# Key transposes for the second half of the sequence moved to DMA, layernorm pipeline rescheduled, and the attention-to-FFN hand-over reordered

A Trainium2 kernel in raw Bass for eight cores, reviewed for correctness before it was run.

## The reference

~~~python
import numpy as np
import jax
import jax.numpy as jnp
def _softmax(x, axis=-1):
    return jax.nn.softmax(x, axis=axis)
def _gelu(x):
    return jax.nn.gelu(x, approximate=True)
def _silu(x):
    return jax.nn.silu(x)
def _sigmoid(x):
    return jax.nn.sigmoid(x)
def _layernorm(x, axis=-1, eps=1e-5):
    m = jnp.mean(x, axis=axis, keepdims=True)
    v = jnp.var(x, axis=axis, keepdims=True)
    return (x - m) / jnp.sqrt(v + eps)
def _scatter_add(tgt, idx, src, axis=0):
    return tgt.at[idx].add(src)
def _segment_sum(src, seg, n):
    return jax.ops.segment_sum(src, seg, n)
kernel_name = 'mk_sandwich_d1_jaxref_1024_bdba94'
def setup_inputs(seed: int = 0):
    np.random.seed(seed)
    _w = jnp.asarray
    def _L0_attn_setup():
        import jax, jax.numpy as jnp
        import numpy as np
        B, S, H = (8, 2048, 1024)
        key = jax.random.key(seed)
        k1, k2, k3 = jax.random.split(key, 3)
        x = jax.random.normal(k1, (B, S, H), dtype=jnp.float32)
        W_qkv = jax.random.normal(k2, (3 * H, H), dtype=jnp.float32) / np.sqrt(H)
        W_out = jax.random.normal(k3, (H, H), dtype=jnp.float32) / np.sqrt(H)
        return {'x': x, 'W_qkv': W_qkv, 'W_out': W_out}
    _L0_attn_in = _L0_attn_setup()
    def _L0_ffn_setup():
        import jax, jax.numpy as jnp
        import numpy as np
        NUM_EXPERTS = 8
        TOP_K = 2
        key = jax.random.key(seed)
        ks = jax.random.split(key, 4)
        B, S, H, F = (4, 4096, 1024, 4096)
        x = jax.random.normal(ks[0], (B, S, H), dtype=jnp.float32)
        router_w = jax.random.normal(ks[1], (H, NUM_EXPERTS), dtype=jnp.float32) * 0.02
        w1 = jax.random.normal(ks[2], (H, F), dtype=jnp.float32) * 0.02
        b1 = jnp.zeros((F,), dtype=jnp.float32)
        w2 = jax.random.normal(ks[3], (F, H), dtype=jnp.float32) * 0.02
        b2 = jnp.zeros((H,), dtype=jnp.float32)
        return {'x': x, 'router_w': router_w, 'w1': w1, 'b1': b1, 'w2': w2, 'b2': b2}
    _L0_ffn_in = _L0_ffn_setup()
    _d = {
        "L0_attn_x": _L0_attn_in["x"],
        "L0_attn_W_qkv": _L0_attn_in["W_qkv"],
        "L0_attn_W_out": _L0_attn_in["W_out"],
        "L0_ffn_router_w": _L0_ffn_in["router_w"],
        "L0_ffn_w1": _L0_ffn_in["w1"],
        "L0_ffn_b1": _L0_ffn_in["b1"],
        "L0_ffn_w2": _L0_ffn_in["w2"],
        "L0_ffn_b2": _L0_ffn_in["b2"],
    }
    _x0 = _d["L0_attn_x"]
    _d["L0_attn_x"] = jax.random.normal(jax.random.fold_in(jax.random.key(seed), 1), (4, 4096, 1024), dtype=_x0.dtype)
    del _x0
    return _d
def reference(L0_attn_x, L0_attn_W_qkv, L0_attn_W_out, L0_ffn_router_w, L0_ffn_w1, L0_ffn_b1, L0_ffn_w2, L0_ffn_b2):
    def _L0_attn_ref(x, W_qkv, W_out):
        import jax, jax.numpy as jnp
        import numpy as np
        B, S, H = (8, 2048, 1024)
        h = x.shape[-1]
        scale = 1.0 / np.sqrt(h).astype(np.float32)
        y = jnp.einsum('bsh,oh->bso', x, W_qkv).reshape(*x.shape, 3)
        q, k, v = (y[..., 0], y[..., 1], y[..., 2])
        scores = jnp.einsum('bqh,bkh->bqk', q, k) * scale
        attn = jax.nn.softmax(scores, axis=-1)
        ctx = jnp.einsum('bqk,bkh->bqh', attn, v)
        out = jnp.einsum('bsh,oh->bso', ctx, W_out)
        return out
    def _L0_ffn_ref(x, router_w, w1, b1, w2, b2):
        import jax, jax.numpy as jnp
        import numpy as np
        NUM_EXPERTS = 8
        TOP_K = 2
        B, S, H = x.shape
        xt = x.reshape(-1, H)
        router_logits = jnp.matmul(xt, router_w)
        router_probs = jax.nn.softmax(router_logits, axis=-1)
        top_k_probs, top_k_indices = jax.lax.top_k(router_probs, TOP_K)
        top_k_probs = top_k_probs / jnp.sum(top_k_probs, axis=-1, keepdims=True)
        one_hot = jax.nn.one_hot(top_k_indices, NUM_EXPERTS, dtype=xt.dtype)
        combine = jnp.einsum('tk,tke->te', top_k_probs, one_hot)
        expert_out = jnp.matmul(jax.nn.gelu(jnp.matmul(xt, w1) + b1), w2) + b2
        out = expert_out * jnp.sum(combine, axis=-1, keepdims=True)
        return out.reshape(B, S, H)
    x = L0_attn_x
    x = x + _layernorm(_L0_attn_ref(_layernorm(x, axis=-1), L0_attn_W_qkv, L0_attn_W_out), axis=-1)
    x = x + _layernorm(_L0_ffn_ref(_layernorm(x, axis=-1), L0_ffn_router_w, L0_ffn_w1, L0_ffn_b1, L0_ffn_w2, L0_ffn_b2), axis=-1)
    return x
~~~

## The kernel before

This version passed the check below.

~~~python
import numpy as np
import ml_dtypes
import concourse.bass as bass
import concourse.mybir as mybir
from concourse.bass_utils import run_bass_kernel_spmd
F32 = mybir.dt.float32
BF16 = mybir.dt.bfloat16
AF = mybir.ActivationFunctionType
ALU = mybir.AluOpType
AX = mybir.AxisListType.X
H = 1024
HC = 8
TQ = 2048
NQT = 16
NQG = 4
TKV = 4096
NKT = 32
FF = 4096
NFC = 32
ENGINES = ("sync", "gpsimd", "vector", "scalar", "tensor")
SEM_OF = {"vector": "vS", "scalar": "sS", "tensor": "tS", "gpsimd": "gS"}
RING = {"sync": ("ySy", 16), "gpsimd": ("yGp", 24)}
SEM_NAMES = (["vS", "sS", "tS", "gS"]
             + [f"ySy{i}" for i in range(16)]
             + [f"yGp{i}" for i in range(24)])
class Queues:
    def __init__(self):
        self.items = {e: [] for e in ENGINES}
        self.count = {n: 0 for n in SEM_NAMES}
        self.issued = {"sync": 0, "gpsimd": 0}
    def put(self, eng, fn, after=(), sig=True):
        name = SEM_OF[eng] if sig else None
        if sig:
            self.count[name] += 1
        self.items[eng].append((tuple(t for t in after if t), fn, name, 1))
        return (name, self.count[name]) if sig else None
    def dma(self, eng, fn, after=()):
        base, size = RING[eng]
        k = self.issued[eng]
        self.issued[eng] += 1
        name = f"{base}{k % size}"
        turn = [(name, self.count[name])] if self.count[name] else []
        self.count[name] += 16
        self.items[eng].append((tuple(t for t in after if t) + tuple(turn),
                                fn, name, 16))
        return (name, self.count[name])
    def now(self, eng):
        n = SEM_OF[eng]
        return (n, self.count[n]) if self.count[n] else None
    def emit(self, block, sems):
        for eng in ENGINES:
            def body(e, items=self.items[eng]):
                seen = {}
                for after, fn, name, inc in items:
                    for s, v in after:
                        if v > seen.get(s, 0):
                            e.wait_ge(sems[s], v)
                            seen[s] = v
                    ins = fn(e)
                    if name is not None:
                        ins.then_inc(sems[name], inc)
            getattr(block, eng)(body)
def build_program():
    nc = bass.Bass("TRN2", target_bir_lowering=False)
    def dram(name, shape, dt, kind="ExternalInput"):
        return nc.dram_tensor(name, shape, dt, kind=kind).ap()
    xo = dram("xo", [TQ, H], F32)
    xr = dram("xr", [TQ, H], F32)
    wq = dram("wq", [H, H], F32)
    wk = dram("wk", [H, H], F32)
    wv = dram("wv", [H, H], F32)
    wo = dram("wo", [H, H], F32)
    w1 = dram("w1", [H, FF], F32)
    w2 = dram("w2", [FF, H], F32)
    b1r = dram("b1r", [128, 32], F32)
    b2t = dram("b2t", [128, H], F32)
    rwr = dram("rwr", [128, 64], F32)
    idb = dram("idb", [128, 128], BF16)
    y = dram("y", [TQ, H], F32, "ExternalOutput")
    qs = dram("qs", [NQT, 128, H], BF16, "Internal")
    x2s = dram("x2s", [NQT, 128, H], F32, "Internal")
    xns = dram("xns", [TQ, H], BF16, "Internal")
    Q = Queues()
    V = lambda fn, after=(), sig=True: Q.put("vector", fn, after, sig)
    A = lambda fn, after=(), sig=True: Q.put("scalar", fn, after, sig)
    G = lambda fn, after=(), sig=True: Q.put("gpsimd", fn, after, sig)
    DS = lambda o, i, after=(): Q.dma(
        "sync", lambda e, o=o, i=i: e.dma_start(o, i), after)
    DG = lambda o, i, after=(): Q.dma(
        "gpsimd", lambda e, o=o, i=i: e.dma_start(o, i), after)
    DT = lambda o, i, after=(): Q.dma(
        "sync", lambda e, o=o, i=i: e.dma_start_transpose(o, i), after)
    def MM(o, l, m, first, last, after=(), sig=False):
        return Q.put("tensor", lambda e, o=o, l=l, m=m, f=first, s=last:
                     e.matmul(o, l, m, start=f, stop=s), after, sig)
    def TP(o, i, after=(), sig=False):
        return Q.put("tensor", lambda e, o=o, i=i:
                     e.transpose(o, i, ident[:, :]), after, sig)
    KB = 1024
    arena = nc.alloc_sbuf_tensor("arena", [128, 212800], mybir.dt.uint8)
    base = nc.sbuf_base - 212800
    def at(name, cols, dt, off):
        return nc.alloc_sbuf_tensor_at(name, [128, cols], dt,
                                       offset=base + off)
    R1, R2 = 0, 64 * KB
    T1, T2, AM, BM = 128 * KB, 144 * KB, 160 * KB, 176 * KB
    ST, QT, SM = 192 * KB, 200 * KB, 204 * KB
    xnT = at("xnT", HC * TKV, BF16, R1)
    w1b = at("w1b", HC * FF, BF16, R1)
    xn = at("xn", NKT * H, BF16, R2)
    w2b = at("w2b", NFC * H, BF16, R2)
    wqb = at("wqb", HC * H, BF16, T1)
    wkb = at("wkb", HC * H, BF16, T2)
    wvb = at("wvb", HC * H, BF16, T1)
    wob = at("wob", HC * H, BF16, T2)
    am = at("am", HC * H, BF16, AM)
    bm = at("bm", HC * H, BF16, BM)
    qst = [at(f"qst{n}", 4 * H, BF16, o)
           for n, o in enumerate((ST, BM, BM + 8 * KB))]
    pb = [at(f"pb{p}", TKV, BF16, T1 + p * 8 * KB) for p in range(2)]
    pT = [at(f"pT{p}", NKT * 128, BF16, T2 + p * 8 * KB) for p in range(2)]
    xf = [at(f"xf{p}", H, F32, AM + p * 4 * KB) for p in range(3)]
    xnb = [at(f"xnb{p}", H, BF16, AM + 12 * KB + p * 2 * KB) for p in range(2)]
    ub = [at(f"ub{p}", H, BF16, ST + p * 2 * KB) for p in range(2)]
    uT = [at(f"uT{p}", H, BF16, ST + 4 * KB + p * 2 * KB) for p in range(2)]
    qt = [at(f"qt{p}", H, BF16, QT + p * 2 * KB) for p in range(2)]
    x2T = [at(f"x2T{p}", HC * 512, BF16, T1 + p * 8 * KB) for p in range(2)]
    h1 = [at("h1a", 16 * 512, BF16, T2), at("h1b", 16 * 512, BF16, BM)]
    x2r = [at(f"x2r{p}", H, F32, AM + p * 4 * KB) for p in range(2)]
    yt = [at(f"yt{p}", H, F32, AM + 8 * KB + p * 4 * KB) for p in range(2)]
    b2b = at("b2b", H, F32, ST)
    small = [SM]
    def sm(name, cols, dt=F32):
        t = at(name, cols, dt, small[0])
        small[0] += (cols * (4 if dt is F32 else 2) + 31) // 32 * 32
        assert small[0] <= 212800
        return t
    ident = sm("ident", 128, BF16)
    eps = sm("eps", 1)
    mhalf = sm("mhalf", 1)
    b1f = sm("b1f", 32)
    rwb = sm("rwb", 64, BF16)
    st = sm("st", 4 * 12)
    mva = sm("mva", 2 * NKT)
    rsa = sm("rsa", NKT)
    nma = sm("nma", NKT)
    nmx = sm("nmx", 8)
    lsm = sm("lsm", 8)
    esm = sm("esm", 8)
    cfs = sm("cfs", 8)
    lws = sm("lws", 8)
    nmi = sm("nmi", 2)
    lsu = sm("lsu", 2)
    lin = sm("lin", 2)
    st1 = sm("st1", 2 * 12)
    st2 = sm("st2", 2 * 12)
    mv1 = sm("mv1", 2 * 2)
    mv2 = sm("mv2", 2 * 2)
    rs1 = sm("rs1", 2)
    rs2 = sm("rs2", 2)
    nm1 = sm("nm1", 2)
    nm2 = sm("nm2", 2)
    rl = sm("rl", 32)
    rmx = sm("rmx", 4)
    rex = sm("rex", 32)
    rsu = sm("rsu", 4)
    rt8 = sm("rt8", 32)
    rw4 = sm("rw4", 8)
    sc = sm("sc", 2 * 4)
    s2 = sm("s2", 2 * 4)
    ve = sm("ve", 2)
    sr = sm("sr", 2)
    pAll = nc.alloc_psum_tensor("pAll", [128, 4096], F32)
    bank = [pAll[:, b * 512:(b + 1) * 512] for b in range(8)]
    pair = [pAll[:, b * 1024:(b + 1) * 1024] for b in range(4)]
    tbank = [pAll[:, b * 512:(b + 1) * 512].bitcast(BF16) for b in range(8)]
    t_eps = V(lambda e: e.memset(eps[:, :], 1e-5))
    t_mh = V(lambda e: e.memset(mhalf[:, :], -0.5))
    t_id = DS(ident[:, :], idb[:, :])
    t_b1 = DS(b1f[:, :], b1r[:, :])
    t_q, t_k, t_x = [], [[], []], []
    def fetch_x(t):
        src = xo if t < NQT else xr
        row = (t % NQT) * 128
        t_x.append(DG(xn[:, t * H:(t + 1) * H], src[row:row + 128, :]))
    for c in range(HC):
        row = slice(c * 128, (c + 1) * 128)
        t_q.append(DG(wqb[:, c * H:(c + 1) * H], wq[row, :]))
        t_k[0].append(DG(wkb[:, c * H:c * H + 512], wk[row, 0:512]))
    for c in range(HC):
        row = slice(c * 128, (c + 1) * 128)
        t_k[1].append(DG(wkb[:, c * H + 512:(c + 1) * H], wk[row, 512:H]))
        if c in (2, 5, 7):
            fetch_x(len(t_x))
    for t in range(3, NQT):
        fetch_x(t)
    t_ln = [None] * NKT
    t_rs = {}
    units = [[t] for t in range(8)] + [[t, t + 1] for t in range(8, NKT, 2)]
    def columns(u, buf):
        t = units[u]
        return buf[:, t[0]:t[-1] + 1]
    def moments(u):
        t = units[u]
        return mva[:, 2 * t[0]:2 * t[-1] + 2].rearrange("p (t k) -> p t k",
                                                        k=2)
    def stats_x(u):
        agg = []
        for t in units[u]:
            s = (t % 4) * 12
            xt = xn[:, t * H:(t + 1) * H]
            a = V(lambda e, s=s, xt=xt: e.bn_stats(st[:, s:s + 6],
                                                   xt[:, 0:512]), [t_x[t]])
            b = V(lambda e, s=s, xt=xt: e.bn_stats(st[:, s + 6:s + 12],
                                                   xt[:, 512:1024]))
            agg.append(V(lambda e, s=s, t=t: e.bn_aggr(
                mva[:, 2 * t:2 * t + 2], st[:, s:s + 12]), [a, b]))
        mv, r = moments(u), columns(u, rsa)
        a = A(lambda e: e.activation(r, mv[:, :, 1], AF.Ln, bias=eps[:, 0:1]),
              agg + [t_eps])
        t_rs[u] = A(lambda e: e.activation(r, r, AF.Exp, scale=-0.5), [a])
    def apply_x(u):
        mv, r, m = moments(u), columns(u, rsa), columns(u, nma)
        a = V(lambda e: e.scalar_tensor_tensor(m, mv[:, :, 0], -1.0, r,
                                               ALU.mult, ALU.mult), [t_rs[u]])
        for t in units[u]:
            xt = xn[:, t * H:(t + 1) * H]
            t_ln[t] = V(lambda e, xt=xt, t=t: e.tensor_scalar(
                xt, xt, rsa[:, t:t + 1], nma[:, t:t + 1], ALU.mult, ALU.add),
                [a])
    units_done = [0]
    def norm_next():
        u = units_done[0]
        if u < len(units):
            stats_x(u)
        if 0 < u <= len(units):
            apply_x(u - 1)
        units_done[0] += 1
    t_xT = [None] * NKT
    free = {}
    def transpose_x(t):
        b = 6 + t % 2
        for j in range(HC):
            tok = TP(tbank[b][:, j * 128:(j + 1) * 128],
                     xn[:, t * H + j * 128:t * H + (j + 1) * 128],
                     [t_ln[t], t_id, free[b]] if j == 0 else (), j == HC - 1)
        dst = xnT[:, :].rearrange("p (c t) -> p c t", t=TKV)[
            :, :, t * 128:(t + 1) * 128]
        src = tbank[b].rearrange("p (c t) -> p c t", c=HC)
        t_xT[t] = free[b] = A(lambda e: e.copy(dst, src), [tok])
    t_am = [[None] * HC, [None] * HC]
    def am_part(i, half, c, b, aft):
        return MM(bank[b], wqb[:, c * H + i * 128:c * H + (i + 1) * 128],
                  wkb[:, c * H + half * 512:c * H + (half + 1) * 512],
                  c == 0, c == HC - 1, aft, c == HC - 1)
    def am_out(i, half, b, done):
        o = am[:, i * H + half * 512:i * H + (half + 1) * 512]
        if half == 1 or i % 2 == 0:
            t = A(lambda e: e.mul(o, bank[b], 0.03125), [done])
        else:
            t = V(lambda e: e.tensor_scalar(o, bank[b], 0.03125, None,
                                            ALU.mult), [done])
        t_am[half][i] = free[b] = t
    for c in range(HC):
        for i in range(HC):
            tok = am_part(i, 0, c, i, [t_q[c], t_k[0][c]] if i == 0 else ())
            if c == HC - 1:
                am_out(i, 0, i, tok)
    norm_next()
    norm_next()
    for c in range(HC):
        for i in range(4):
            aft = [t_k[1][c]] if i == 0 else []
            if c == 0:
                aft.append(free[i])
            tok = am_part(i, 1, c, i, aft)
            if c == HC - 1:
                am_out(i, 1, i, tok)
    for i in range(4, HC):
        b = i if i < 6 else i - 6
        for c in range(HC):
            tok = am_part(i, 1, c, b, [free[b]] if c == 0 else ())
        t = i - 4
        if t == 0:
            transpose_x(0)
            norm_next()
            am_out(i, 1, b, tok)
        elif t == 1:
            am_out(i, 1, b, tok)
            transpose_x(1)
            norm_next()
        else:
            am_out(i, 1, b, tok)
            if t == 2:
                norm_next()
            transpose_x(t)
    t_amm = tok
    t_v, t_o = [], []
    for c in range(0, HC, 2):
        t_v.append(DG(
            wvb[:, c * H:(c + 2) * H].rearrange("p (c o) -> p c o", c=2),
            wv[c * 128:(c + 2) * 128, :].rearrange("(c p) o -> p c o", p=128),
            [t_amm]))
        t_o.append(DG(
            wob[:, c * H:(c + 2) * H].rearrange("p (c o) -> p c o", c=2),
            wo[c * 128:(c + 2) * 128, :].rearrange("(c p) o -> p c o", p=128),
            [t_amm]))
    for t in range(NQT, NKT):
        fetch_x(t)
    t_rw = DG(rwb[:, :], rwr[:, :])
    t_qs = [None] * NQT
    rot = [2]
    def next_free():
        b = rot[0] % 6
        rot[0] += 1
        return b
    def project_q(g, j, toks):
        b = next_free()
        for i in range(HC):
            aft = []
            if i == 0:
                aft = [free[b]] + t_xT[4 * g:4 * g + 4]
            if g == 0 and j % 4 == 0:
                aft.append(t_am[j // 4][i])
            tok = MM(bank[b], am[:, i * H + j * 128:i * H + (j + 1) * 128],
                     xnT[:, i * TKV + g * 512:i * TKV + (g + 1) * 512],
                     i == 0, i == HC - 1, aft, i == HC - 1)
        o = qst[g % 3][:, :].rearrange("p (k j t) -> p k j t", k=4,
                                       j=HC)[:, :, j]
        s = bank[b].rearrange("p (k t) -> p k t", k=4)
        war = t_qs[4 * (g - 3)] if g >= 3 else None
        free[b] = A(lambda e: e.copy(o, s), [tok, war])
        toks.append(free[b])
    t_bm = []
    def form_b(n):
        hc, half = n // 2, n % 2
        b = next_free()
        for c in range(HC):
            aft = [free[b]] if c == 0 else []
            if n == 0:
                aft += [t_v[c // 2], t_o[c // 2]]
            tok = MM(bank[b], wvb[:, c * H + hc * 128:c * H + (hc + 1) * 128],
                     wob[:, c * H + half * 512:c * H + (half + 1) * 512],
                     c == 0, c == HC - 1, aft, c == HC - 1)
        o = bm[:, hc * H + half * 512:hc * H + (half + 1) * 512]
        free[b] = V(lambda e: e.tensor_copy(o, bank[b]),
                    [tok, t_qs[4], t_qs[8]])
        t_bm.append(free[b])
    norm_at = {0: (0, 0, 1, 2, 4, 6), 1: (0, 2), 3: (0, 2, 4, 6)}
    for g in range(NQG):
        toks = []
        for j in range(HC):
            for k in norm_at.get(g, ()):
                if k == j:
                    norm_next()
            project_q(g, j, toks)
            if j % 2 == 1:
                transpose_x(4 * (g + 1) + j // 2)
        d = DS(qs[4 * g:4 * g + 4].rearrange("k p f -> p k f"),
               qst[g % 3][:, :].rearrange("p (k f) -> p k f", k=4), toks)
        for k in range(4):
            t_qs[4 * g + k] = d
    for n in range(16):
        if n < 5:
            norm_next()
        form_b(n)
        if n < 12:
            transpose_x(20 + n)
    t_bmm = Q.now("tensor")
    t_qt, t_xf = {}, {}
    t_s, t_exp, t_cf, t_resc, t_pT = {}, {}, {}, {}, {}
    t_ctx, t_ub, t_uT, t_out = {}, {}, {}, {}
    t_x2, t_x2s, t_xnb, t_xns = {}, {}, {}, {}
    t_rstd = {}
    pair_free = {}
    out_free = [free[6], free[7]]
    def load_q(i):
        t_qt[i] = DS(qt[i % 2][:, :], qs[i],
                     [t_qs[i], t_s.get((i - 2, 3))])
    def load_x(i):
        t_xf[i] = DG(xf[i % 3][:, :], xo[i * 128:(i + 1) * 128, :],
                     [t_x2s.get(i - 3), t_xnb.get(i - 3), t_qs[NQT - 1]])
    def scores(i, c):
        p = i % 2
        pr = c % 2
        aft = [t_qt[i]]
        if i == 0:
            aft += t_xT[8 * c:8 * c + 8]
        if i == 0 and c < 2:
            aft += [free[2 * pr], free[2 * pr + 1]]
        else:
            aft.append(pair_free[pr])
        for j in range(HC):
            for hf in range(2):
                k = c * 1024 + hf * 512
                tok = MM(bank[2 * pr + hf], qt[p][:, j * 128:(j + 1) * 128],
                         xnT[:, j * TKV + k:j * TKV + k + 512],
                         j == 0, j == HC - 1,
                         aft if j == 0 and hf == 0 else (),
                         j == HC - 1 and hf == 1)
        t_s[(i, c)] = tok
        n = nmx[:, p * 4 + c:p * 4 + c + 1]
        mx = V(lambda e: e.tensor_reduce(n, pair[pr], AX, ALU.max,
                                         negate=True),
               [tok, t_cf.get(i - 2)])
        o = pb[p][:, c * 1024:(c + 1) * 1024]
        l = lsm[:, p * 4 + c:p * 4 + c + 1]
        pair_free[pr] = t_exp[(i, c)] = A(
            lambda e: e.activation(o, pair[pr], AF.Exp, bias=n, accum_out=l),
            [mx, t_bmm, t_cf.get(i - 2), t_pT.get(i - 2)])
    def softmax_tail(i):
        p = i % 2
        sl = slice(p * 4, p * 4 + 4)
        nm_, l_, e_, c_, w_ = (x[:, sl] for x in (nmx, lsm, esm, cfs, lws))
        mi, su, li = (x[:, p:p + 1] for x in (nmi, lsu, lin))
        a = V(lambda e: e.tensor_reduce(mi, nm_, AX, ALU.min),
              [t_exp[(i, 3)]])
        a = A(lambda e: e.activation(e_, nm_, AF.Exp, bias=mi, scale=-1.0),
              [a])
        a = V(lambda e: e.tensor_tensor(w_, e_, l_, ALU.mult), [a])
        a = V(lambda e: e.reduce_sum(su, w_, axis=AX), [a])
        a = V(lambda e: e.reciprocal(li, su), [a])
        t_cf[i] = V(lambda e: e.tensor_scalar(c_, e_, li, None, ALU.mult),
                    [a])
    def rescale(i):
        p = i % 2
        t_resc[i] = []
        for c in range(4):
            o = pb[p][:, c * 1024:(c + 1) * 1024]
            t_resc[i].append(V(lambda e, o=o, c=c: e.tensor_scalar(
                o, o, cfs[:, p * 4 + c:p * 4 + c + 1], None, ALU.mult),
                [t_cf[i]]))
    def transpose_p(i):
        p = i % 2
        t_pT[i] = DT(pT[p][:, :].rearrange("p (b q) -> p b q", q=128),
                     pb[p][:, :], t_resc[i] + [t_ctx.get(i - 2), t_bmm])
    def context(i):
        p = i % 2
        for kb in range(NKT):
            for hf in range(2):
                aft = []
                if hf == 0 and kb == 0:
                    aft = [t_pT[i], t_ub.get(i - 1)]
                    if i == 0:
                        aft += [free[4], free[5]]
                tok = MM(bank[4 + hf], pT[p][:, kb * 128:(kb + 1) * 128],
                         xn[:, kb * H + hf * 512:kb * H + (hf + 1) * 512],
                         kb == 0, kb == NKT - 1, aft,
                         kb == NKT - 1 and hf == 1)
        t_ctx[i] = tok
    def copy_u(i):
        o = ub[i % 2][:, :]
        t_ub[i] = A(lambda e: e.copy(o, pair[2]),
                    [t_ctx[i], t_uT.get(i - 2), t_qs[NQT - 1]])
    def transpose_u(i):
        p = i % 2
        t_uT[i] = DT(uT[p][:, :].rearrange("p (b q) -> p b q", q=128),
                     ub[p][:, :], [t_ub[i], t_out.get(i - 2)])
    def out_proj(i):
        p = i % 2
        for j in range(HC):
            for hf in range(2):
                aft = []
                if j == 0 and hf == 0:
                    aft = [t_uT[i]] + out_free
                    if i == 0:
                        aft += t_bm
                tok = MM(bank[6 + hf], uT[p][:, j * 128:(j + 1) * 128],
                         bm[:, j * H + hf * 512:j * H + (hf + 1) * 512],
                         j == 0, j == HC - 1, aft, j == HC - 1 and hf == 1)
        t_out[i] = tok
    def norm_small(i, src, stt, mv, rs, nm, after):
        p = i % 2
        s = p * 12
        a = V(lambda e: e.bn_stats(stt[:, s:s + 6], src[:, 0:512]), after)
        b = V(lambda e: e.bn_stats(stt[:, s + 6:s + 12], src[:, 512:1024]))
        a = V(lambda e: e.bn_aggr(mv[:, 2 * p:2 * p + 2], stt[:, s:s + 12]),
              [a, b])
        r = rs[:, p:p + 1]
        a = A(lambda e: e.activation(r, mv[:, 2 * p + 1:2 * p + 2], AF.Ln,
                                     bias=eps[:, 0:1]), [a])
        a = A(lambda e: e.activation(r, r, AF.Exp, scale=-0.5), [a])
        return V(lambda e: e.scalar_tensor_tensor(
            nm[:, p:p + 1], mv[:, 2 * p:2 * p + 1], -1.0, r,
            ALU.mult, ALU.mult), [a])
    def finish_a(i):
        p = i % 2
        x = xf[i % 3][:, :]
        a = norm_small(i, pair[3], st1, mv1, rs1, nm1, [t_out[i]])
        a = A(lambda e: e.activation(x, x, AF.Identity, bias=nm1[:, p:p + 1]),
              [a, t_xf[i]])
        t_x2[i] = V(lambda e: e.scalar_tensor_tensor(
            x, pair[3], rs1[:, p:p + 1], x, ALU.mult, ALU.add), [a])
        out_free[:] = [t_x2[i]]
        t_x2s[i] = DG(x2s[i], x, [t_x2[i]])
    def finish_b(i):
        p = i % 2
        x = xf[i % 3][:, :]
        o = xnb[p][:, :]
        a = norm_small(i, x, st2, mv2, rs2, nm2, [t_x2[i]])
        t_xnb[i] = A(lambda e: e.activation(
            o, x, AF.Identity, bias=nm2[:, p:p + 1], scale=rs2[:, p:p + 1]),
            [a, t_xns.get(i - 2)])
        t_xns[i] = DG(xns[i * 128:(i + 1) * 128, :], o, [t_xnb[i]])
    t_x2T, t_w1, t_w2, t_f1 = {}, [], [], {}
    def load_x2T(g):
        war = [t_pT[NQT - 2 + g]] if g < 2 else [t_f1[(g - 2, NFC - 1)]]
        t_x2T[g] = DT(x2T[g % 2][:, :].rearrange("p (c t) -> p c t", t=512),
                      xns[g * 512:(g + 1) * 512, :],
                      [t_xns[4 * g + k] for k in range(4)] + war)
    def load_w1():
        for n in range(8):
            t_w1.append(DG(
                w1b[:, :].rearrange("p (c f) -> p c f", f=FF)[
                    :, :, n * 512:(n + 1) * 512],
                w1[:, n * 512:(n + 1) * 512].rearrange("(c p) f -> p c f",
                                                       p=128),
                [t_s[(NQT - 1, n // 2)]]
                + ([t_x2T[0]] if n < 2
                   else [t_pT[NQT - 1], t_uT[NQT - 2]])))
    def load_w2():
        for n in range(8):
            t_w2.append(DG(
                w2b[:, n * 4 * H:(n + 1) * 4 * H].rearrange(
                    "p (c o) -> p c o", c=4),
                w2[n * 512:(n + 1) * 512, :].rearrange("(c p) o -> p c o",
                                                       p=128),
                [t_ctx[NQT - 1]]))
    load_q(0)
    load_q(1)
    load_x(0)
    load_x(1)
    for c in range(4):
        scores(0, c)
    softmax_tail(0)
    rescale(0)
    transpose_p(0)
    for i in range(NQT - 1):
        last = i == NQT - 2
        if i >= 1:
            copy_u(i - 1)
            transpose_u(i - 1)
        if last:
            load_x2T(0)
        scores(i + 1, 0)
        scores(i + 1, 1)
        scores(i + 1, 2)
        if i >= 1 and not last:
            out_proj(i - 1)
            finish_a(i - 1)
        scores(i + 1, 3)
        if i + 2 < NQT:
            load_q(i + 2)
        if i >= 1 and not last:
            finish_b(i - 1)
        if i + 2 < NQT:
            load_x(i + 2)
        softmax_tail(i + 1)
        rescale(i + 1)
        context(i)
        transpose_p(i + 1)
    copy_u(NQT - 2)
    transpose_u(NQT - 2)
    load_w1()
    out_proj(NQT - 3)
    finish_a(NQT - 3)
    finish_b(NQT - 3)
    context(NQT - 1)
    load_w2()
    out_proj(NQT - 2)
    finish_a(NQT - 2)
    finish_b(NQT - 2)
    t_h1, t_f2, t_y, t_ys, t_x2r, t_s2 = ({} for _ in range(6))
    f_free = {0: t_exp[(NQT - 1, 2)], 1: t_exp[(NQT - 1, 2)],
              2: t_exp[(NQT - 1, 3)], 3: t_exp[(NQT - 1, 3)]}
    o_free = {}
    t_b2 = None
    slot = [0]
    def next_bank():
        b = slot[0] % 4
        slot[0] += 1
        return b
    def ffn1(g, fc):
        b = next_bank()
        aft = [f_free[b], t_w1[fc // 4], t_x2T[g]]
        for j in range(HC):
            tok = MM(bank[b], w1b[:, j * FF + fc * 128:j * FF + (fc + 1) * 128],
                     x2T[g % 2][:, j * 512:(j + 1) * 512],
                     j == 0, j == HC - 1, aft if j == 0 else (), j == HC - 1)
        t_f1[(g, fc)] = tok
        o = h1[fc // 16][:, (fc % 16) * 512:(fc % 16 + 1) * 512]
        war = [t_ctx[NQT - 1], t_out.get(NQT - 1)] if g == 0 else []
        f_free[b] = t_h1[(g, fc)] = A(
            lambda e: e.activation(o, bank[b], AF.Gelu_apprx_tanh,
                                   bias=b1f[:, fc:fc + 1]),
            [tok, t_b1] + war)
    def router(g):
        q = g % 2
        b = next_bank()
        for k in range(4):
            for j in range(HC):
                tok = MM(bank[b][:, k * 8:(k + 1) * 8],
                         x2T[q][:, j * 512 + k * 128:j * 512 + (k + 1) * 128],
                         rwb[:, j * 8:(j + 1) * 8], j == 0, j == HC - 1,
                         [f_free[b], t_rw] if k == 0 and j == 0 else (),
                         k == 3 and j == HC - 1)
        v4 = lambda x: x.rearrange("p (t k) -> p t k", k=8)
        wide = lambda x: x.unsqueeze(2).to_broadcast([128, 4, 8])
        lg, ex = v4(rl[:, :]), v4(rex[:, :])
        a = V(lambda e: e.tensor_reduce(rmx[:, :], v4(bank[b][:, 0:32]), AX,
                                        ALU.max), [tok, t_s2.get(g - 1)])
        a = V(lambda e: e.tensor_tensor(lg, v4(bank[b][:, 0:32]),
                                        wide(rmx[:, :]), ALU.subtract), [a])
        f_free[b] = a
        a = A(lambda e: e.activation(rex[:, :], rl[:, :], AF.Exp), [a])
        a = V(lambda e: e.tensor_reduce(rsu[:, :], ex, AX, ALU.add), [a])
        a = V(lambda e: e.reciprocal(rsu[:, :], rsu[:, :]), [a])
        a = V(lambda e: e.tensor_tensor(lg, ex, wide(rsu[:, :]), ALU.mult),
              [a])
        tops = []
        for k in range(4):
            tops.append(V(lambda e, k=k: e.max(rt8[:, k * 8:(k + 1) * 8],
                                               rl[:, k * 8:(k + 1) * 8]), [a]))
        t8 = v4(rt8[:, :])
        a = V(lambda e: e.tensor_tensor(rsu[:, :], t8[:, :, 0], t8[:, :, 1],
                                        ALU.add), tops)
        a = V(lambda e: e.reciprocal(rsu[:, :], rsu[:, :]), [a])
        a0 = V(lambda e: e.tensor_tensor(rw4[:, 0:4], t8[:, :, 0], rsu[:, :],
                                         ALU.mult), [a])
        a1 = V(lambda e: e.tensor_tensor(rw4[:, 4:8], t8[:, :, 1], rsu[:, :],
                                         ALU.mult), [a])
        s = sc[:, q * 4:(q + 1) * 4]
        z = s2[:, q * 4:(q + 1) * 4]
        a = V(lambda e: e.tensor_tensor(s, rw4[:, 0:4], rw4[:, 4:8], ALU.add),
              [a0, a1])
        t_s2[g] = V(lambda e: e.tensor_tensor(z, s, s, ALU.mult), [a])
    def ffn2_part(g, k, pr, fc, hf):
        aft = [t_h1[(g, fc)]]
        if g == 0:
            aft.append(t_w2[fc // 4])
        if fc == 0:
            aft.append(o_free.get(pr))
            if pr < 2:
                aft += [f_free[2 * pr], f_free[2 * pr + 1]]
        l = h1[fc // 16][:, (fc % 16) * 512 + k * 128:
                         (fc % 16) * 512 + (k + 1) * 128]
        return MM(bank[2 * pr + hf], l,
                  w2b[:, fc * H + hf * 512:fc * H + (hf + 1) * 512],
                  fc == 0, fc == NFC - 1, aft, fc == NFC - 1)
    def ffn2(g, ks, prs):
        for fc in range(NFC):
            for k, pr in zip(ks, prs):
                for hf in range(2):
                    t_f2[(4 * g + k, hf)] = ffn2_part(g, k, pr, fc, hf)
    def ffn2_by_halves(g, k, pr):
        for hf in range(2):
            for fc in range(NFC):
                t_f2[(4 * g + k, hf)] = ffn2_part(g, k, pr, fc, hf)
    def load_x2r(t):
        war = [t_y.get(t - 2)]
        if t < 2:
            war += [t_x2s[13 + x] for x in range(3)] + [t_xnb[15]]
        t_x2r[t] = DG(x2r[t % 2][:, :], x2s[t], war + [t_x2s[t]])
    def finish_y(g, k, pr, cuts=(0, 1024)):
        t = 4 * g + k
        p = t % 2
        x, o = x2r[p], yt[p]
        parts = [slice(a, b) for a, b in zip(cuts[:-1], cuts[1:])]
        war = [t_x2s[15], t_xns[15], t_xns[14]] if t < 2 else t_ys[t - 2]
        s = p * 12
        st_done = []
        for n, c in enumerate(parts):
            a = V(lambda e, c=c: e.tensor_tensor(
                o[:, c], pair[pr][:, c], b2b[:, c], ALU.add),
                [t_f2[(t, (c.stop - 1) // 512)], t_b2] + war)
            for h in range(c.start // 512, c.stop // 512):
                st_done.append(V(lambda e, h=h: e.bn_stats(
                    st1[:, s + 6 * h:s + 6 * h + 6],
                    o[:, h * 512:(h + 1) * 512]), [a]))
        o_free[pr] = a
        if pr < 2:
            f_free[2 * pr] = f_free[2 * pr + 1] = a
        a = V(lambda e: e.bn_aggr(mv1[:, 2 * p:2 * p + 2], st1[:, s:s + 12]),
              st_done)
        mean, var = mv1[:, 2 * p:2 * p + 1], mv1[:, 2 * p + 1:2 * p + 2]
        q = (g % 2) * 4 + k
        v_, r_, n_ = (x_[:, p:p + 1] for x_ in (ve, sr, nm1))
        a = V(lambda e: e.tensor_scalar(v_, var, s2[:, q:q + 1], 1e-5,
                                        ALU.mult, ALU.add), [a, t_s2[g]])
        a = G(lambda e: e.tensor_tensor(rs1[:, p:p + 1], v_, mhalf[:, :],
                                        ALU.pow), [a, t_mh])
        a = V(lambda e: e.tensor_scalar(r_, rs1[:, p:p + 1], sc[:, q:q + 1],
                                        None, ALU.mult), [a])
        t_n = V(lambda e: e.scalar_tensor_tensor(n_, mean, -1.0, r_, ALU.mult,
                                                 ALU.mult), [a])
        t_ys[t] = []
        for c in parts:
            a = A(lambda e, c=c: e.activation(x[:, c], x[:, c], AF.Identity,
                                              bias=n_), [t_n, t_x2r[t]])
            t_y[t] = V(lambda e, c=c: e.scalar_tensor_tensor(
                o[:, c], o[:, c], r_, x[:, c], ALU.mult, ALU.add), [a])
            t_ys[t].append(DS(y[t * 128:(t + 1) * 128, c], o[:, c],
                              [t_y[t]]))
    copy_u(NQT - 1)
    transpose_u(NQT - 1)
    for fc in range(14):
        ffn1(0, fc)
    out_proj(NQT - 1)
    finish_a(NQT - 1)
    finish_b(NQT - 1)
    t_b2 = DS(b2b[:, :], b2t[:, :], [t_out[NQT - 1], t_uT[NQT - 1]])
    o_free = {2: t_ub[NQT - 1], 3: t_x2[NQT - 1]}
    for g in range(4):
        if g + 1 < 4:
            load_x2T(g + 1)
        for fc in range(14 if g == 0 else 0, 20):
            ffn1(g, fc)
        router(g)
        for fc in range(20, NFC):
            ffn1(g, fc)
        load_x2r(4 * g)
        load_x2r(4 * g + 1)
        if g == 0:
            ffn2(0, (0, 1), (2, 3))
            for k in range(2):
                finish_y(0, k, 2 + k)
                load_x2r(k + 2)
            for k in (2, 3):
                ffn2(0, (k,), (k - 2,))
                finish_y(0, k, k - 2)
            continue
        for k in range(4):
            pr = 2 + k % 2
            if g == 3 and k == 3:
                ffn2_by_halves(g, k, pr)
                finish_y(g, k, pr, (0, 512, 1024))
            else:
                ffn2(g, (k,), (pr,))
                finish_y(g, k, pr)
            if k < 2:
                load_x2r(4 * g + k + 2)
    ends = [(n, v) for n, v in Q.count.items() if n[0] == "y" and v]
    Q.put("sync", lambda e: e.nop(), ends, sig=False)
    sems = {n: nc.alloc_semaphore(n) for n in SEM_NAMES}
    with nc.Block("init") as b0:
        for n, eng in enumerate(ENGINES):
            def clear(e, own=SEM_NAMES[n::len(ENGINES)]):
                for s in own:
                    e.sem_clear(sems[s])
            getattr(b0, eng)(clear)
    with nc.Block() as block:
        Q.emit(block, sems)
    return nc
def _prep_inputs(L0_attn_x, L0_attn_W_qkv, L0_attn_W_out, L0_ffn_router_w,
                 L0_ffn_w1, L0_ffn_b1, L0_ffn_w2, L0_ffn_b2):
    f32 = np.float32
    x = np.ascontiguousarray(np.asarray(L0_attn_x, dtype=f32))
    Wqkv = np.asarray(L0_attn_W_qkv, dtype=f32)
    Wout = np.asarray(L0_attn_W_out, dtype=f32)
    rw = np.asarray(L0_ffn_router_w, dtype=f32)
    w1 = np.ascontiguousarray(np.asarray(L0_ffn_w1, dtype=f32))
    w2 = np.ascontiguousarray(np.asarray(L0_ffn_w2, dtype=f32))
    b1 = np.asarray(L0_ffn_b1, dtype=f32)
    b2 = np.asarray(L0_ffn_b2, dtype=f32)
    wq_ = np.ascontiguousarray(Wqkv[0::3, :])
    wk_ = np.ascontiguousarray(Wqkv[1::3, :])
    wv_ = np.ascontiguousarray(Wqkv[2::3, :])
    wo_ = np.ascontiguousarray(Wout.T)
    b1r = np.ascontiguousarray(b1.reshape(32, 128).T)
    b2t = np.ascontiguousarray(np.broadcast_to(b2, (128, H)))
    rwr = np.ascontiguousarray(rw.reshape(8, 128, 8).transpose(1, 0, 2)
                               .reshape(128, 64))
    idb = np.eye(128, dtype=ml_dtypes.bfloat16)
    shared = dict(wq=wq_, wk=wk_, wv=wv_, wo=wo_, w1=w1, w2=w2,
                  b1r=b1r, b2t=b2t, rwr=rwr, idb=idb)
    in_maps = []
    for c in range(8):
        b, h = c // 2, c % 2
        m = dict(shared)
        m["xo"] = np.ascontiguousarray(x[b, h * TQ:(h + 1) * TQ, :])
        m["xr"] = np.ascontiguousarray(x[b, (1 - h) * TQ:(2 - h) * TQ, :])
        in_maps.append(m)
    return in_maps
def kernel(L0_attn_x, L0_attn_W_qkv, L0_attn_W_out, L0_ffn_router_w,
           L0_ffn_w1, L0_ffn_b1, L0_ffn_w2, L0_ffn_b2):
    in_maps = _prep_inputs(L0_attn_x, L0_attn_W_qkv, L0_attn_W_out,
                           L0_ffn_router_w, L0_ffn_w1, L0_ffn_b1,
                           L0_ffn_w2, L0_ffn_b2)
    nc = build_program()
    res = run_bass_kernel_spmd(nc, in_maps, core_ids=list(range(8)))
    out = np.empty((4, 4096, 1024), dtype=np.float32)
    for c in range(8):
        b, h = c // 2, c % 2
        out[b, h * TQ:(h + 1) * TQ, :] = res.results[c]["y"]
    return out
~~~

## The change

The change takes work off TensorE and ScalarE. Token tiles 16 to 31 are transposed into `xnT` by DMA as soon as they are normalised, and the layernorm units are spread out again so that each `apply_x` comes just ahead of the transpose that needs it. The copies out of `form_b` move to ScalarE. At the end of attention, `w1` is loaded earlier and the first FFN matmuls run before the last context. The last two row tiles avoid ScalarE normalisation by using a GpSimd power and VectorE arithmetic, and the last output tile is centred while its scale is still being computed.

~~~diff
--- before.py
+++ after.py
@@ -193,8 +193,12 @@
         if c in (2, 5, 7):
             fetch_x(len(t_x))
     for t in range(3, NQT):
         fetch_x(t)
+    t_xT = [None] * NKT
+    def keys(t):
+        return xnT[:, :].rearrange("p (c t) -> p c t", t=TKV)[
+            :, :, t * 128:(t + 1) * 128]
     t_ln = [None] * NKT
     t_rs = {}
     units = [[t] for t in range(8)] + [[t, t + 1] for t in range(8, NKT, 2)]
     def columns(u, buf):
@@ -227,26 +231,30 @@
             xt = xn[:, t * H:(t + 1) * H]
             t_ln[t] = V(lambda e, xt=xt, t=t: e.tensor_scalar(
                 xt, xt, rsa[:, t:t + 1], nma[:, t:t + 1], ALU.mult, ALU.add),
                 [a])
+            if t >= NQT:
+                t_xT[t] = DT(keys(t), xt, [t_ln[t]])
     units_done = [0]
+    applied = [0]
+    def norm_apply():
+        if applied[0] < units_done[0]:
+            apply_x(applied[0])
+            applied[0] += 1
     def norm_next():
         u = units_done[0]
-        if u < len(units):
-            stats_x(u)
-        if 0 < u <= len(units):
-            apply_x(u - 1)
+        stats_x(u)
+        if applied[0] < u:
+            norm_apply()
         units_done[0] += 1
-    t_xT = [None] * NKT
     free = {}
     def transpose_x(t):
         b = 6 + t % 2
         for j in range(HC):
             tok = TP(tbank[b][:, j * 128:(j + 1) * 128],
                      xn[:, t * H + j * 128:t * H + (j + 1) * 128],
                      [t_ln[t], t_id, free[b]] if j == 0 else (), j == HC - 1)
-        dst = xnT[:, :].rearrange("p (c t) -> p c t", t=TKV)[
-            :, :, t * 128:(t + 1) * 128]
+        dst = keys(t)
         src = tbank[b].rearrange("p (c t) -> p c t", c=HC)
         t_xT[t] = free[b] = A(lambda e: e.copy(dst, src), [tok])
     t_am = [[None] * HC, [None] * HC]
     def am_part(i, half, c, b, aft):
@@ -284,16 +292,12 @@
         if t == 0:
             transpose_x(0)
             norm_next()
             am_out(i, 1, b, tok)
-        elif t == 1:
+        else:
+            if t == 1:
+                norm_next()
             am_out(i, 1, b, tok)
-            transpose_x(1)
-            norm_next()
-        else:
-            am_out(i, 1, b, tok)
-            if t == 2:
-                norm_next()
             transpose_x(t)
     t_amm = tok
     t_v, t_o = [], []
     for c in range(0, HC, 2):
@@ -342,31 +346,32 @@
             tok = MM(bank[b], wvb[:, c * H + hc * 128:c * H + (hc + 1) * 128],
                      wob[:, c * H + half * 512:c * H + (half + 1) * 512],
                      c == 0, c == HC - 1, aft, c == HC - 1)
         o = bm[:, hc * H + half * 512:hc * H + (half + 1) * 512]
-        free[b] = V(lambda e: e.tensor_copy(o, bank[b]),
-                    [tok, t_qs[4], t_qs[8]])
+        free[b] = A(lambda e: e.copy(o, bank[b]), [tok, t_qs[4], t_qs[8]])
         t_bm.append(free[b])
-    norm_at = {0: (0, 0, 1, 2, 4, 6), 1: (0, 2), 3: (0, 2, 4, 6)}
+    norm_at = {0: (0, 0, 1, 2, 6), 1: (0, 3, 6), 3: (2, 4, 6)}
     for g in range(NQG):
         toks = []
         for j in range(HC):
             for k in norm_at.get(g, ()):
                 if k == j:
                     norm_next()
+            if g == 2 and j == 0:
+                norm_apply()
             project_q(g, j, toks)
-            if j % 2 == 1:
+            if j % 2 == 1 and g < 3:
                 transpose_x(4 * (g + 1) + j // 2)
         d = DS(qs[4 * g:4 * g + 4].rearrange("k p f -> p k f"),
                qst[g % 3][:, :].rearrange("p (k f) -> p k f", k=4), toks)
         for k in range(4):
             t_qs[4 * g + k] = d
     for n in range(16):
-        if n < 5:
+        if n in (1, 3, 5, 7, 9):
             norm_next()
+        elif n == 10:
+            norm_apply()
         form_b(n)
-        if n < 12:
-            transpose_x(20 + n)
     t_bmm = Q.now("tensor")
     t_qt, t_xf = {}, {}
     t_s, t_exp, t_cf, t_resc, t_pT = {}, {}, {}, {}, {}
     t_ctx, t_ub, t_uT, t_out = {}, {}, {}, {}
@@ -468,28 +473,43 @@
                 tok = MM(bank[6 + hf], uT[p][:, j * 128:(j + 1) * 128],
                          bm[:, j * H + hf * 512:j * H + (hf + 1) * 512],
                          j == 0, j == HC - 1, aft, j == HC - 1 and hf == 1)
         t_out[i] = tok
+    def rstd_gp(i, mv, r, after):
+        p = i % 2
+        a = V(lambda e: e.tensor_scalar(ve[:, p:p + 1],
+                                        mv[:, 2 * p + 1:2 * p + 2], 1e-5,
+                                        None, ALU.add), after)
+        return G(lambda e: e.tensor_tensor(r, ve[:, p:p + 1], mhalf[:, :],
+                                           ALU.pow), [a, t_mh])
     def norm_small(i, src, stt, mv, rs, nm, after):
         p = i % 2
         s = p * 12
         a = V(lambda e: e.bn_stats(stt[:, s:s + 6], src[:, 0:512]), after)
         b = V(lambda e: e.bn_stats(stt[:, s + 6:s + 12], src[:, 512:1024]))
         a = V(lambda e: e.bn_aggr(mv[:, 2 * p:2 * p + 2], stt[:, s:s + 12]),
               [a, b])
         r = rs[:, p:p + 1]
-        a = A(lambda e: e.activation(r, mv[:, 2 * p + 1:2 * p + 2], AF.Ln,
-                                     bias=eps[:, 0:1]), [a])
-        a = A(lambda e: e.activation(r, r, AF.Exp, scale=-0.5), [a])
+        if i >= NQT - 2:
+            a = rstd_gp(i, mv, r, [a])
+        else:
+            a = A(lambda e: e.activation(r, mv[:, 2 * p + 1:2 * p + 2], AF.Ln,
+                                         bias=eps[:, 0:1]), [a])
+            a = A(lambda e: e.activation(r, r, AF.Exp, scale=-0.5), [a])
         return V(lambda e: e.scalar_tensor_tensor(
             nm[:, p:p + 1], mv[:, 2 * p:2 * p + 1], -1.0, r,
             ALU.mult, ALU.mult), [a])
     def finish_a(i):
         p = i % 2
         x = xf[i % 3][:, :]
         a = norm_small(i, pair[3], st1, mv1, rs1, nm1, [t_out[i]])
-        a = A(lambda e: e.activation(x, x, AF.Identity, bias=nm1[:, p:p + 1]),
-              [a, t_xf[i]])
+        if i >= NQT - 2:
+            a = V(lambda e: e.tensor_scalar(x, x, nm1[:, p:p + 1], None,
+                                            ALU.add), [a, t_xf[i]])
+        else:
+            a = A(lambda e: e.activation(x, x, AF.Identity,
+                                         bias=nm1[:, p:p + 1]),
+                  [a, t_xf[i]])
         t_x2[i] = V(lambda e: e.scalar_tensor_tensor(
             x, pair[3], rs1[:, p:p + 1], x, ALU.mult, ALU.add), [a])
         out_free[:] = [t_x2[i]]
         t_x2s[i] = DG(x2s[i], x, [t_x2[i]])
@@ -497,28 +517,29 @@
         p = i % 2
         x = xf[i % 3][:, :]
         o = xnb[p][:, :]
         a = norm_small(i, x, st2, mv2, rs2, nm2, [t_x2[i]])
-        t_xnb[i] = A(lambda e: e.activation(
-            o, x, AF.Identity, bias=nm2[:, p:p + 1], scale=rs2[:, p:p + 1]),
-            [a, t_xns.get(i - 2)])
+        if i >= NQT - 2:
+            t_xnb[i] = V(lambda e: e.tensor_scalar(
+                o, x, rs2[:, p:p + 1], nm2[:, p:p + 1], ALU.mult, ALU.add),
+                [a, t_xns.get(i - 2)])
+        else:
+            t_xnb[i] = A(lambda e: e.activation(
+                o, x, AF.Identity, bias=nm2[:, p:p + 1],
+                scale=rs2[:, p:p + 1]), [a, t_xns.get(i - 2)])
         t_xns[i] = DG(xns[i * 128:(i + 1) * 128, :], o, [t_xnb[i]])
     t_x2T, t_w1, t_w2, t_f1 = {}, [], [], {}
     def load_x2T(g):
         war = [t_pT[NQT - 2 + g]] if g < 2 else [t_f1[(g - 2, NFC - 1)]]
         t_x2T[g] = DT(x2T[g % 2][:, :].rearrange("p (c t) -> p c t", t=512),
                       xns[g * 512:(g + 1) * 512, :],
                       [t_xns[4 * g + k] for k in range(4)] + war)
-    def load_w1():
-        for n in range(8):
-            t_w1.append(DG(
-                w1b[:, :].rearrange("p (c f) -> p c f", f=FF)[
-                    :, :, n * 512:(n + 1) * 512],
-                w1[:, n * 512:(n + 1) * 512].rearrange("(c p) f -> p c f",
-                                                       p=128),
-                [t_s[(NQT - 1, n // 2)]]
-                + ([t_x2T[0]] if n < 2
-                   else [t_pT[NQT - 1], t_uT[NQT - 2]])))
+    def load_w1(n, after):
+        t_w1.append(DG(
+            w1b[:, :].rearrange("p (c f) -> p c f", f=FF)[
+                :, :, n * 512:(n + 1) * 512],
+            w1[:, n * 512:(n + 1) * 512].rearrange("(c p) f -> p c f", p=128),
+            [t_s[(NQT - 1, n // 2)], after]))
     def load_w2():
         for n in range(8):
             t_w2.append(DG(
                 w2b[:, n * 4 * H:(n + 1) * 4 * H].rearrange(
@@ -558,19 +579,8 @@
         softmax_tail(i + 1)
         rescale(i + 1)
         context(i)
         transpose_p(i + 1)
-    copy_u(NQT - 2)
-    transpose_u(NQT - 2)
-    load_w1()
-    out_proj(NQT - 3)
-    finish_a(NQT - 3)
-    finish_b(NQT - 3)
-    context(NQT - 1)
-    load_w2()
-    out_proj(NQT - 2)
-    finish_a(NQT - 2)
-    finish_b(NQT - 2)
     t_h1, t_f2, t_y, t_ys, t_x2r, t_s2 = ({} for _ in range(6))
     f_free = {0: t_exp[(NQT - 1, 2)], 1: t_exp[(NQT - 1, 2)],
               2: t_exp[(NQT - 1, 3)], 3: t_exp[(NQT - 1, 3)]}
     o_free = {}
@@ -587,10 +597,15 @@
             tok = MM(bank[b], w1b[:, j * FF + fc * 128:j * FF + (fc + 1) * 128],
                      x2T[g % 2][:, j * 512:(j + 1) * 512],
                      j == 0, j == HC - 1, aft if j == 0 else (), j == HC - 1)
         t_f1[(g, fc)] = tok
+        return lambda: gelu(g, fc, b, tok)
+    def gelu(g, fc, b, tok):
         o = h1[fc // 16][:, (fc % 16) * 512:(fc % 16 + 1) * 512]
-        war = [t_ctx[NQT - 1], t_out.get(NQT - 1)] if g == 0 else []
+        war = []
+        if g == 0:
+            war = [t_ctx[NQT - 2] if fc < 8 else t_ctx[NQT - 1]
+                   if fc < 16 else t_out[NQT - 1]]
         f_free[b] = t_h1[(g, fc)] = A(
             lambda e: e.activation(o, bank[b], AF.Gelu_apprx_tanh,
                                    bias=b1f[:, fc:fc + 1]),
             [tok, t_b1] + war)
@@ -688,37 +703,64 @@
         a = V(lambda e: e.tensor_scalar(v_, var, s2[:, q:q + 1], 1e-5,
                                         ALU.mult, ALU.add), [a, t_s2[g]])
         a = G(lambda e: e.tensor_tensor(rs1[:, p:p + 1], v_, mhalf[:, :],
                                         ALU.pow), [a, t_mh])
+        centred = []
+        if len(parts) > 1:
+            centred = [V(lambda e, c=c: e.tensor_scalar(
+                o[:, c], o[:, c], mean, None, ALU.subtract), st_done)
+                for c in parts]
         a = V(lambda e: e.tensor_scalar(r_, rs1[:, p:p + 1], sc[:, q:q + 1],
                                         None, ALU.mult), [a])
-        t_n = V(lambda e: e.scalar_tensor_tensor(n_, mean, -1.0, r_, ALU.mult,
-                                                 ALU.mult), [a])
+        if not centred:
+            t_n = V(lambda e: e.scalar_tensor_tensor(
+                n_, mean, -1.0, r_, ALU.mult, ALU.mult), [a])
+            a = A(lambda e: e.activation(x[:, :], x[:, :], AF.Identity,
+                                         bias=n_), [t_n, t_x2r[t]])
         t_ys[t] = []
         for c in parts:
-            a = A(lambda e, c=c: e.activation(x[:, c], x[:, c], AF.Identity,
-                                              bias=n_), [t_n, t_x2r[t]])
             t_y[t] = V(lambda e, c=c: e.scalar_tensor_tensor(
-                o[:, c], o[:, c], r_, x[:, c], ALU.mult, ALU.add), [a])
+                o[:, c], o[:, c], r_, x[:, c], ALU.mult, ALU.add),
+                [a, t_x2r[t]] + centred)
             t_ys[t].append(DS(y[t * 128:(t + 1) * 128, c], o[:, c],
                               [t_y[t]]))
+    load_w1(0, t_pT[NQT - 2])
+    load_w1(1, t_x2T[0])
+    load_w1(2, t_x2T[0])
+    copy_u(NQT - 2)
+    transpose_u(NQT - 2)
+    for n in range(3, 8):
+        load_w1(n, t_uT[NQT - 2])
+    out_proj(NQT - 3)
+    finish_a(NQT - 3)
+    finish_b(NQT - 3)
+    for fc in range(4):
+        ffn1(0, fc)()
+    context(NQT - 1)
+    load_w2()
     copy_u(NQT - 1)
     transpose_u(NQT - 1)
-    for fc in range(14):
-        ffn1(0, fc)
+    out_proj(NQT - 2)
+    finish_a(NQT - 2)
+    finish_b(NQT - 2)
+    for fc in range(4, 16):
+        ffn1(0, fc)()
+    held = [ffn1(0, fc) for fc in (16, 17, 18)]
     out_proj(NQT - 1)
+    for h in held:
+        h()
     finish_a(NQT - 1)
     finish_b(NQT - 1)
     t_b2 = DS(b2b[:, :], b2t[:, :], [t_out[NQT - 1], t_uT[NQT - 1]])
     o_free = {2: t_ub[NQT - 1], 3: t_x2[NQT - 1]}
     for g in range(4):
         if g + 1 < 4:
             load_x2T(g + 1)
-        for fc in range(14 if g == 0 else 0, 20):
-            ffn1(g, fc)
+        for fc in range(19 if g == 0 else 0, 22):
+            ffn1(g, fc)()
         router(g)
-        for fc in range(20, NFC):
-            ffn1(g, fc)
+        for fc in range(22, NFC):
+            ffn1(g, fc)()
         load_x2r(4 * g)
         load_x2r(4 * g + 1)
         if g == 0:
             ffn2(0, (0, 1), (2, 3))
~~~

## The check

The check is the build for the chip, then a run in the instruction-level simulator with its race detector on. The run must end, and the outputs must be finite and agree with the reference within bounds. The ways it can end:

A. it passes
B. a data race: two accesses to the same memory (SBUF, PSUM or DRAM) that nothing orders, a PSUM bank conflict among them
C. a semaphore race: a wait that different increments can meet, or an increment or clear that is not ordered with a wait and can change what the wait sees
D. deadlock or hang: instructions wait on each other for ever, whether the build finds the cycle, the simulator stops, or the run times out
E. NaN or inf turns up in an output or on the way
F. wrong values: finite, but they differ from the reference by more than the check allows
G. a read of memory that was never written or still holds another tile's data, or an access out of bounds
H. the build refuses the kernel: no space, an operand or instruction that the hardware rules do not allow, or a check of the builder such as low-precision accumulation
I. the chip stops the program with an error

## The review, before the run

The riskiest part is the new `norm_next`/`norm_apply` schedule. Tokens are captured while the program is being built, and `Queues.put` silently drops a token that is still `None` (`tuple(t for t in after if t)`). Every `transpose_x(t)` must therefore be built after the `apply_x` that sets `t_ln[t]`.

**Counting the units.** `units` has 8 singles and 12 pairs, 20 in all. `norm_next` for unit u does the stats of u and then applies u-1 if that is not yet applied.
- Two calls stand before the second half of the `am` loops: stats 0 and 1, apply 0.
- i=4 (t=0): `transpose_x(0)`, then stats 2, apply 1.
- i=5 (t=1): stats 3, apply 2, then `transpose_x(1)`.
- i=6: `transpose_x(2)`; `t_ln[2]` is set.
- i=7: `transpose_x(3)`; only units 0 to 2 are applied, so `t_ln[3]` is still `None`.

Unit 3 is applied by the next `norm_next`, at g=0, j=0. The old code had a third call in this loop (`if t == 2: norm_next()`), and it is gone.

**Does anything else order that pair?** TensorE's first transpose of tile 3 keeps only `t_id` and `free[7]`, the copy of tile 1. The earlier wait on `t_ln[2]` lies behind stats 3 on VectorE, so the load of tile 3 is covered.

The in-place `tensor_scalar(xt, xt, rsa..., nma...)` on tile 3 comes later in VectorE's queue. It waits on `t_rs[3]`, which ScalarE issues before the copy of tile 1. No wait on VectorE covers TensorE's transpose 3, and none on TensorE covers this write.

After `t_ln[2]`, TensorE does transpose 2, eight matmuls and transpose 3, while VectorE does stats 4 and apply 3. The two can overlap. This is an unordered SBUF read and write of `xn[:, 3*H:4*H]`.

The data could hide it. Inputs are standard normal, so unnormalised rows differ from normalised ones by only a few percent. The race detector does not depend on values.

**Rest of the schedule.**
- Tiles 4 to 15: each unit is applied before its transpose. Unit 7 is applied at g=0 j=6 before tile 7; unit 11 is applied by `norm_apply` at g=2 j=0 before tiles 14 and 15.
- `norm_next` is called 2+2+5+3+3+5 = 20 times, so `units[u]` stays in range. `norm_apply` at n=10 applies unit 19.

**Checked and found safe.**
- DMA transposes: each waits on `t_ln[t]`, set just above; `scores(0, c)` waits on `t_xT[8*c:8*c+8]`; all issue from the sync queue, so there is one transposing stream. The destination's inner runs are 128 contiguous bf16.
- `form_b` on ScalarE: it still waits on `t_qs[4]` and `t_qs[8]` for the `qst` overlay; `t_bm` carries the new tokens.
- `load_w1(n)`: `t_s[(15, n//2)]` covers the 512 keys that chunk n overwrites.
- `gelu` hazards: fc 0–7 lie on `pT[0]` (`t_ctx[14]`), fc 8–15 on `pT[1]` (`t_ctx[15]`), and the rest on `bm` (`t_out[15]`). The held closures run after `out_proj(15)`, so that token exists.
- Held matmuls use banks 0 to 2, and bank 3 follows; `f_free` is updated before reuse.
- `rstd_gp`: VectorE waits on GpSimd before `ve` is rewritten; older ScalarE reads of `rs2` are ordered through later ScalarE and TensorE waits.
- `centred`: it reads `mean` without naming `bn_aggr`, but VectorE already waited on it for `v_`.
- **Checked and found safe** aside, queue order: `load_w2` ahead of the GpSimd power waits on context 15, which needs nothing after it. No cycle found.

The least trusted place is `transpose_x(t)` at t=3 in the `for i in range(4, HC)` loop.

A 4%, B 89%, C 1%, D 1%, E 0.5%, F 2%, G 0.5%, H 2%, I 0%.
Forecast: B

## The result

The version failed with a data race.

~~~text
RaceCondition: Single-core race (core 0)
WRITE(xn_45) without proper synchronization with prior op READ(xn_45) which is PE instruction #153, but this WRITE is only synchronized with PE instructions through #112.
Prior Instruction I-3486 :  PE Matmult out=[dt.bfloat16@pAll_set+7168:[[8192, 128], [1, 128]]] in=[dt.bfloat16@ident_80_set:[[128, 128], [1, 128]], dt.bfloat16@xn_45_set+3072:[[32768, 128], [1, 128]]] start_tensor_calc=True stop_tensor_calc=True is_transpose=True tile_size=(128, 128) tile_position=(0, 0) 
Current Instruction I-1009 : DVE TensorScalarPtr out=[dt.bfloat16@xn_45_set+3072:[[32768, 128], [1, 1024]]] in=[dt.bfloat16@xn_45_set+3072:[[32768, 128], [1, 1024]], dt.float32@rsa_87_set+3:[[32, 128], [1, 1]], dt.float32@nma_88_set+3:[[32, 128], [1, 1]]] op0=AluOpType.mult reverse0=False op1=AluOpType.add reverse1=False apply_transpose=False is_tensor_scalar_addr=False is_scalar_tensor_tensor=False is_tensor_tensor_scan=False negate_second_output=False  update:S[vS]++1
~~~

## The repair

A later version passed the same check. Against the failing version:

~~~diff
--- before.py
+++ after.py
@@ -294,7 +294,7 @@
             norm_next()
             am_out(i, 1, b, tok)
         else:
-            if t == 1:
+            if t != 2:
                 norm_next()
             am_out(i, 1, b, tok)
             transpose_x(t)
@@ -349,7 +349,7 @@
         o = bm[:, hc * H + half * 512:hc * H + (half + 1) * 512]
         free[b] = A(lambda e: e.copy(o, bank[b]), [tok, t_qs[4], t_qs[8]])
         t_bm.append(free[b])
-    norm_at = {0: (0, 0, 1, 2, 6), 1: (0, 3, 6), 3: (2, 4, 6)}
+    norm_at = {0: (0, 1, 2, 6), 1: (0, 3, 6), 3: (2, 4, 6)}
     for g in range(NQG):
         toks = []
         for j in range(HC):
~~~

## Which parts matter

Each of these was run through the same check:

- only the part of the repair at lines 297 to 297 (from `if t == 1:`) of the failing version: was refused by the build ("IndexError: list index out of range /   line 831, in kernel: nc = build_program() /   line 370, in build_program: norm_next()")
- only the part of the repair at lines 352 to 352 (from `norm_at = {0: (0, 0, 1, 2, 6), 1: (0, 3, 6), 3: (2, 4, 6)}`) of the failing version: failed with a data race, as before

## Why

`Queues.put` keeps only tokens that exist when an instruction is built: `tuple(t for t in after if t)`. `transpose_x(t)` names `t_ln[t]`, which `apply_x` sets. If the transpose is built first, the entry is `None` and the wait vanishes without an error.

Each `norm_next()` takes the statistics of unit u and applies the unit before it if that is not yet applied. Two calls precede the `for i in range(4, HC)` loop. In that loop the failing version has one call at t=0 and one at t=1. At t=1, unit 2 is therefore the last applied. `transpose_x(3)` at t=3 is built with `t_ln[3]` still `None`. Unit 3 is applied by the first `norm_next()` at g=0, j=0, after that transpose in build order. The version before had a third call in the loop, `if t == 2: norm_next()`, which applied unit 3 in time.

The message fits this count. Both accesses start at `xn_45_set+3072`, which is 3*1024 and so tile 3. The writer uses `rsa_87_set+3` and `nma_88_set+3`. The reader's output `pAll_set+7168` is the start of bank 7, which is `6 + t % 2` for t=3.

TensorE issues these instructions up to the read:
- The two `am` loops give 64 + 32 = 96 matmuls.
- i=4 adds 8 matmuls and 8 transposes, ending at 112.
- i=5 ends at 128 and i=6 at 144.
- i=7 adds 8 matmuls, ending at 152.

PE instruction #153 is therefore the first transpose of tile 3. #112 is the last transpose of tile 0. The write waits, through `t_rs[3]`, on ScalarE's `Exp` for unit 3. ScalarE issues that after the copy of tile 0, which waited on #112. Nothing takes VectorE further, so its in-place write is unordered with #153. In the other direction, TensorE's transpose of tile 3 waits only on `t_id` and `free[7]`.

In the repair, `if t != 2:` adds a `norm_next()` at t=3, before `transpose_x(t)`. That call does the statistics of unit 4 and applies unit 3. `t_ln[3]` then exists and TensorE waits for the normalisation. This cures the missing dependency rather than quieting the check.

The `norm_at` line keeps the total at 20 calls for 20 units. The failing version dropped the guard `if u < len(units)`. With the loop line alone there are 21 calls, and the last, at n=9, reaches `units[20]`: the IndexError shown. That the line alone would remove the race is a reading of the code, because the build stopped first.

The `norm_at` line alone leaves unit 3 applied at g=0, j=0, and the race stays. By count it also leaves 19 calls, so unit 19 never gets its statistics; no run shows that effect separately. Together the two lines move one call from g=0, j=0 to t=3, and the state from j=1 onward is unchanged.

The DMA transposes, `form_b` on ScalarE, `rstd_gp`, the `w1` loads and the held FFN matmuls are untouched by the repair, so they have nothing to do with this failure. The evidence does not settle whether the values would have left the bounds, since the race was reported as the failure.

## On a chip

It could do harm on a chip: TensorE could transpose tile 3 raw or partly normalised, and ScalarE's copy would carry that into `xnT`, which feeds queries and scores, while `context` reads the normalised `xn`. This rests on the code and on the Trainium skill's "Trainium Architecture — The Big Picture", which says the engines run independently and that unsynchronised access to the same memory is a real hazard. How far the output would move is not shown.

## The review in hindsight

The forecast was right and the place was named. The deciding step was to count the calls trip by trip and compare them with the transposes: "only units 0 to 2 are applied, so `t_ln[3]` is still `None`". It was joined to the fact that `Queues.put` drops a missing token without complaint.

The review then looked for an indirect order in both directions. It found that `t_rs[3]` is issued on ScalarE before the copy of tile 1, which agrees with the tool's limit of #112. It also kept the small numerical effect apart from the race, and so did not choose wrong values or a pass.

Its count of 20 calls was right too, and it shows why the repair, which leaves the bound guard out, removes one call as well as adding one. No real flaw shows in the part that the runs reach.

## What to carry to other kernels

Where dependencies are tokens captured while the program is built, and a missing token is dropped silently, check that each producer is built before its consumer whenever a schedule is moved. Count producer calls against consumer trips one by one, including the last trip of a loop that lost a call. Count the total as well: once a bound guard is gone and the calls already match the units, adding a call in one place needs one removed elsewhere or the guard restored, as the IndexError showed.
